# A change to a kernel

A Trainium2 kernel in raw Bass. Each change is traced through the code before it is run; then its result is given, and at the end why.

## The inputs

From the reference program:

~~~python
kernel_name = 'mk_xattn_ffn_d1_seqx_r4_185b08'
~~~

The reference program's inputs, by name, type and shape:

~~~text
x: float32 [8, 512, 256]
ctx_1024: float32 [8, 512, 256]
fside_1xSxS2_0: float32 [1, 512, 512]
mask_BxS2_bk0: bool [8, 512]
L0_xattn_in_proj_w: float32 [768, 256]
L0_xattn_in_proj_b: float32 [768]
L0_xattn_out_proj_w: float32 [256, 256]
L0_xattn_out_proj_b: float32 [256]
L0_ffn_w_gate: float32 [704, 256]
L0_ffn_w_up: float32 [704, 256]
L0_ffn_w_down: float32 [256, 704]
~~~

## The kernel

This version passes the check below. Parts that the changes do not touch are left out, as marked.

~~~python
from contextlib import ExitStack
import concourse.bass as bass
from concourse import mybir
P = 128
F32 = mybir.dt.float32
F32R = mybir.dt.float32r
U32 = mybir.dt.uint32
U8 = mybir.dt.uint8
ALU = mybir.AluOpType
ACT = mybir.ActivationFunctionType
AX = mybir.AxisListType
H, D = 16, 16
# ... lines 13 to 20 left out
def xattn_ffn(nc, x, ctx, bias, mask, w_in, b_in, w_out, b_out, w_gate, w_up, w_down, out):
    B, S, E = x.shape
    I = w_gate.shape[0]
    NT = S // P
    EC = E // P
# ... lines 26 to 37 left out
    RING = 13
# ... lines 39 to 44 left out
    with cx:
        def sb(name, shape, dt=F32):
            return cx.enter_context(nc.sbuf_tensor(name, shape, dt))
        def sem(name):
            return cx.enter_context(nc.semaphore(name))
        ident = sb("ident", [P, P])
# ... lines 51 to 70 left out
        prob = cut(RING, S)
# ... lines 72 to 76 left out
        ctx_n = cut(NT, E)
        xnT = cut(EC, S)
# ... lines 79 to 81 left out
        vv = cut(EC, SC, 8 * VW + 2 * D - VW + 1)
        v_hold = cut(SC, 8, D)
        O_sb = cut(S)
        O_n = cut(NT, E)
        oT = cut(EC, S)
        at_w_dn = used[0]
        w_dnT = cut(IC, E)
        w_outT = cut(EC, E)
        bv_bc = cut(E)
# ... lines 91 to 100 stand in the diff
        rstd = sb("rstd", [P, NT])
        stats2 = sb("stats2", [P, 2, 6])
        mean_var_b = sb("mean_var_b", [P, NT, 2])
        neg_ident = sb("neg_ident", [P, P], F32R)
        var_eps2 = sb("var_eps2", [P, NT])
        mask_u8 = sb("mask_u8", [P, S], U8)
# ... lines 107 to 112 stand in the diff
        GU = 2 * I
        w_gu_high = stack[:, (2 * N_OCT - 3) % SLOTS, :, :, :].rearrange("p x k s -> p (x k s)")[:, 0:EC * GU].rearrange("p (c n) -> p c n", c=EC)
        kv_hl = sb("kv_hl", [P, 4 * EC * S], F32R)
        ctxT_high, ctxT_low, w_kv_high, w_kv_low = (
            kv_hl[:, i * EC * S:(i + 1) * EC * S].rearrange("p (c s) -> p c s", c=EC) for i in range(4))
        assert 2 * E == S and EC * GU <= 4 * EC * S
        w_gu_low = kv_hl[:, 0:EC * GU].rearrange("p (c n) -> p c n", c=EC)
# ... lines 120 to 160 left out
        psum = cx.enter_context(nc.psum_tensor("psum", [P, 8, 512], F32))
        ps_score, ps_O = psum[:, 0:3, :], psum[:, 6, :]
        ps_T = (psum[:, 3, :], psum[:, 7, :])
        M0, M1 = psum[:, 4, :], psum[:, 5, :]
        DRAIN_T = [psum[:, (0, 2, 1)[i % 3], :] for i in range(8)]
# ... lines 166 to 168 left out
        x0_in, xnext_in, xrest_in, x2_in, w_in_sem, w_out_sem, ctx_in, mask_in, small_in = (
            sem(n) for n in ("x0_in", "xnext_in", "xrest_in", "x2_in", "w_in", "w_out", "ctx_in", "mask_in", "small_in"))
# ... lines 171 to 174 left out
        wT_ready, wk_high, wk_low = sem("wT_ready"), sem("wk_high"), sem("wk_low")
        wv_high, wv_low = sem("wv_high"), sem("wv_low")
        woT_ready, woT_taken = sem("woT_ready"), sem("woT_taken")
# ... lines 178 to 186 left out
        k_ready, k_taken = sem("k_ready"), sem("k_taken")
        v_ready, v_taken, v_moved = sem("v_ready"), sem("v_taken"), sem("v_moved")
        o_ready, o_taken = sem("o_ready"), sem("o_taken")
        q_high, q_low = sem("q_high"), sem("q_low")
# ... lines 191 to 196 stand in the diff
        stats_step, meanvar_ready = sem("stats_step"), sem("meanvar_ready")
        vareps_step, rstd_ready = sem("vareps_step"), sem("rstd_ready")
        xn_ready = sem("xn_ready")
        xbo_ready = sem("xbo_ready")
# ... lines 201 to 222 left out
        def wait(eng, s, value):
            if isinstance(value, int) and value <= 0:
                return
            eng.wait_ge(s, value)
# ... lines 227 to 229 left out
        def plain(eng):
            eng.sem_inc(waited, 1)
# ... lines 232 to 256 left out
        WEIGHTS_AT = {8: (0, M0), 10: (1, M0), 12: (2, M0), 16: (3, M1), 21: (4, M0), 23: (5, M0), 25: (6, M0), 28: (7, M1),
# ... lines 258 to 266 left out
        def ffn_loop(eng, step, start=-2):
# ... lines 268 to 273 left out
            with eng.Fori(lo // UNROLL, hi // UNROLL) as group:
# ... lines 275 to 279 left out
            return not isinstance(m, int) or 0 <= m < ROWS
        def one(m):
            return bass.ds(m, 1)
        def blocks(a):
# ... lines 284 to 298 stand in the diff
            sp.dma_start(ctx_n[:, :, :], ctx_v[:, 0]).then_inc(ctx_in, 16)
            w_in_v = w_in.rearrange("(c p) e -> p c e", p=P)
            sp.dma_start(w_nat[:, 0:4, :], w_in_v[:, 0:4, :]).then_inc(w_in_sem, 16)
            with nc.allow_non_contiguous_dma(reason="biases, 4 bytes a row"):
                sp.dma_start(b_qk[:, :], b_in[0:2 * E].rearrange("(c p) -> p c", p=P)).then_inc(small_in, 16)
            sp.dma_start(bv_bc, b_in[2 * E:3 * E].rearrange("(o e) -> o e", o=1).to_broadcast([P, E])).then_inc(small_in, 16)
            sp.dma_start(bo_bc, b_out.rearrange("(o e) -> o e", o=1).to_broadcast([P, E])).then_inc(small_in, 16)
            sp.dma_start(mask_u8[:, :], mask[0:1, :].to_broadcast([P, S])).then_inc(mask_in, 16)
            for tt in range(NT):
                sp.dma_start(bias_m[:, tt, :], bias_v[:, tt, :]).then_inc(bias_in[tt], 16)
            sp.dma_start(w_nat[:, 4:6, :], w_in_v[:, 4:6, :]).then_inc(w_out_sem, 16)
            sp.dma_start(w_nat[:, 6:8, :], w_out.rearrange("(c p) e -> p c e", p=P)).then_inc(w_out_sem, 16)
# ... lines 311 to 325 left out
            def planes_of(m, qk, high_low, ready, done, split):
                for part in range(2):
                    wait(sp, ready[part], m + 1)
                    for i in split[part]:
                        sp.dma_start(planes[:, qk, i], high_low[:, part, :].bitcast(F32)).then_inc(done, 16)
            def planes_q(m):
                planes_of(m, 0, q_hl, (q_high, q_low), q_plane, ((0, 1), (2,)))
            def planes_k(m):
                planes_of(m, 1, k_hl, (k_high, k_low), k_plane, ((0, 2), (1,)))
            heads = planes.rearrange("(x r) k i d s -> r k (i d) x s", r=2)
            def stack_quad(m, h, qk):
                slot = (2 * m + h) % SLOTS
                for r in range(2):
                    sp.dma_start(stack[64 * r:64 * r + 48, slot, :, 2 if qk else r, :].bitcast(F32),
                                 heads[r, qk, :, 2 * h:2 * h + 2]).then_inc(stacked[slot], 16)
            def stack_octet(m):
                wait(sp, q_plane, 48 * (m + 1))
                wait(sp, k_plane, 48 * (m + 1))
                for h in range(2):
                    wait(sp, score_ready, STEPS * (2 * m + h - SLOTS + 1))
# ... lines 346 to 368 stand in the diff
            planes_free(0)
            planes_q(1)
            def bias_again(b, tt):
                sp.wait_ge(biased, b * 2 * TILES + TILES + 2 * (8 + 2 * tt + 2))
                sp.dma_start(bias_m[:, tt, :], bias_v[:, tt, :]).then_inc(bias_in[tt], 16)
            def body(b):
                last = is_last(b)
                planes_k(2 * b + 1)
                if last:
                    sp.wait_ge(k_low, N_OCT)
                    weights_in(range(5, 6))
                stack_octet(2 * b + 1)
                if not last:
                    wait(sp, maskneg_ready, b + 1)
                    sp.dma_start(mask_u8[:, :], mask[one(b + 1), :].to_broadcast([P, S])).then_inc(mask_in, 16)
                if is_first(b):
                    sp.dma_start(x1[:, 3 * NT:ROWS, :], x_v[:, 3 * NT:ROWS, :]).then_inc(xrest_in, 16)
                if not last:
# ... lines 387 to 400 left out
                    if not has_next2(b):
                        sp.wait_ge(q_ready, N_OCT)
                        sp.wait_ge(q_low, N_OCT)
# ... lines 404 to 418 left out
        def _(pool):
            pool.memset(ident[:, :], 0.0).then_inc(const_step, 1)
# ... lines 421 to 425 left out
            def rstd_of(bp):
                pool.wait_ge(meanvar_ready, 4 * (bp + 1))
                pool.tensor_tensor(var_eps[:, :], mean_var[:, :, 1], eps_t[:, :], ALU.add).then_inc(vareps_step, 1)
                pool.wait_ge(vareps_step, bp + 1)
                pool.tensor_tensor(rstd[:, :], var_eps[:, :], neg_half[:, :], ALU.pow).then_inc(rstd_ready, 1)
            def rstd2_of(b):
                pool.wait_ge(meanvar2_ready, 4 * (b + 1))
                pool.tensor_tensor(var_eps2[:, :], mean_var_b[:, :, 1], eps_t[:, :], ALU.add).then_inc(vareps2_step, 1)
# ... lines 434 to 436 left out
            def add_bo(bp, half):
                pool.wait_ge(xn_ready, 4 * (bp + 1))
                rows = x1[:, bass.ds(bp * NT + 2 * half, 2), :]
                pool.tensor_tensor(rows, rows, bo_bc.unsqueeze(1).to_broadcast([P, 2, E]), ALU.add).then_inc(xbo_ready, 1)
            def low_q(m):
                pool.wait_ge(q_high, m + 1)
                pool.tensor_tensor(ql, q32, qh.bitcast(F32), ALU.subtract).then_inc(q_low, 1)
            def low_k(m):
                pool.wait_ge(k_high, m + 1)
                pool.tensor_tensor(kl, k32, kh.bitcast(F32), ALU.subtract).then_inc(k_low, 1)
            def bias_of(b, tt):
                pool.wait_ge(maskneg_ready, b + 1)
                pool.wait_ge(bias_in[tt], 16 * (b + 1))
                pool.tensor_tensor(bias_m[:, tt, :], bias_m[:, tt, :], mask_neg, ALU.add).then_inc(bias_ready, 1)
            def move_v(b):
                pool.wait_ge(v_taken, 2 * b + 2)
                wait(pool, pv_ready, 8 * b)
                dst = vv[:, 1, :, 0:8 * VW].rearrange("p c (h m) -> p c h m", m=VW)[:, :, :, 0:D]
                bv = bv_bc[:, P:2 * P].rearrange("p (h d) -> p h d", d=D)
                pool.tensor_tensor(dst, v_hold, bv.unsqueeze(1).to_broadcast([P, SC, 8, D]), ALU.add).then_inc(v_moved, 1)
            def less_max(n, s, r):
                slot = (TILES * n + 2 * s + r) % RING
                pool.wait_ge(biased, TILES * n + 2 * s + r + 1)
                pool.tensor_tensor(prob[:, slot, :], prob[:, slot, :], neg_max[:, slot:slot + 1].to_broadcast([P, S]),
                                   ALU.subtract).then_inc(less_pool, 1)
            def weights_scale(z):
                pool.wait_ge(gw_max, z + 1)
                wait(pool, gw_q, z - 3)
                pool.tensor_scalar(w_s[:, z % 4, :], w_am[:, z % 4, :], -1.0 / 6.0, -MIN_SCALE, ALU.mult, ALU.min)
                pool.tensor_scalar(w_r[:, z % 4, :], w_am[:, z % 4, :], TIE_DOWN / 6.0, MIN_SCALE, ALU.mult, ALU.max).then_inc(gw_scaled, 1)
            def weights_piece(z):
# ... lines 468 to 489 stand in the diff
                    n, o, s = place(b, S_)
                    for r in range(2):
                        if not by_act(n, s, r):
                            less_max(n, s, r)
                    if S_ == 5 and first:
                        low_q(1)
                    if S_ == (6 if first else 1):
# ... lines 497 to 504 stand in the diff
                        rstd_of(b + 2)
                    if S_ == 13 and not last:
                        low_q(2 * b + 2)
                    if S_ == 17 and not last:
                        low_k(2 * b + 2)
                    if S_ in ((24, 26) if first else (19, 21)) and has_next2(b):
                        add_bo(b + 2, S_ // 26 if first else S_ // 20)
                    if S_ == 26 and not first:
# ... lines 513 to 523 left out
            def step(n, par):
# ... lines 525 to 532 left out
                pool.tensor_tensor(blocks(f_hq[:, par, 0:I]), blocks(f_hu), spread(f_s[:, 1 - par, 0:NHB], NHB),
                                   ALU.mult).then_inc(fhq_ready, 1)
            ffn_loop(pool, step)
        @block.scalar
        def _(act):
            def maskneg(b):
                act.wait_ge(mask_in, 16 * (b + 1))
                wait(act, bias_ready, 4 * b)
                act.activation(mask_neg, mask_u8[:, :], ACT.Copy, scale=MASKED).then_inc(maskneg_ready, 1)
            def take_tx(bp, i, src):
                act.wait_ge(tx_ready, 2 * bp + i + 1)
                act.activation(xnT[:, i, :], src, ACT.Copy).then_inc(tx_taken, 1)
            def take_tc(bp, i, src):
                act.wait_ge(tc_ready, 2 * bp + i + 1)
                act.activation(ctxT_high[:, i, :], src, ACT.Copy).then_inc(tc_taken, 1)
            def take_q(m, o, src):
                act.wait_ge(q_ready, m + 1)
                wait(act, q_low, m)
                act.activation(q32, src, ACT.Identity, bias=b_q4[:, o:o + 1], scale=SCALE).then_inc(q_taken, 1)
            def take_k(m, o, src):
                act.wait_ge(k_ready, m + 1)
                wait(act, k_low, m)
                act.activation(k32, src, ACT.Identity, bias=b_qk[:, EC + o:EC + o + 1]).then_inc(k_taken, 1)
            def take_O(n, h):
                act.wait_ge(pv_ready, 4 * n + 2 * h + 2)
                wait(act, ot_ready, 2 * n + h)
                act.activation(O_sb, ps_O, ACT.Copy).then_inc(O_taken, 1)
            def take_oT(m, o, src):
                act.wait_ge(oT_ready, m + 1)
                wait(act, o_ready, m - o)
                act.activation(oT[:, o, :], src, ACT.Copy).then_inc(oT_taken, 1)
            def weights_abs(z):
                act.wait_ge(gw_mul, z + 1)
                wait(act, gw_y, z if z < 3 else z - 1)
                act.activation(wt(z), wq(z), ACT.Abs, scale=PULL).then_inc(gw_abs, 1)
            def take_weights(z, bank):
# ... lines 569 to 571 left out
                if g < 2:
                    act.wait_ge(score_ready, TILES * (N_OCT - 1))
                    cols = min(2 * P, I - m * P)
                    act.activation(w_gu_high[:, :, g * I + m * P:g * I + m * P + cols], src[:, :, 0:cols], ACT.Copy).then_inc(gwT_taken, 1)
                elif m < IC - 2:
                    act.activation(w_dnT[:, m:m + 2, :], src, ACT.Copy).then_inc(gwT_taken, 1)
                else:
                    act.activation(w_dnT[:, m, :], src[:, 0, :], ACT.Copy)
                    act.activation(w_dnT[0:ILAST, m + 1, :], src[0:ILAST, 1, :], ACT.Copy).then_inc(gwT_taken, 1)
            def exp_tile(n, s, r):
                u, (h, kk, tt) = s // 4, parts(s)
# ... lines 583 to 585 left out
                act.activation(probT[:, u % 2, 2 * kk + r, :, (tt % 2) * P:(tt % 2 + 1) * P], src.rearrange("p (c t) -> p c t", c=SC),
                               ACT.Exp, scale=1.0 if by_act(n, s, r) else -1.0).then_inc(exp_ready, 1)
            def less_max(n, s, r):
                slot = (TILES * n + 2 * s + r) % RING
                act.wait_ge(biased, TILES * n + 2 * s + r + 1)
                act.activation(prob[:, slot, :], prob[:, slot, :], ACT.Identity, bias=neg_max[:, slot:slot + 1],
                               scale=-1.0).then_inc(less_act, 1)
            for i in range(2):
                take_tc(0, i, psum[:, 4 + i, :])
            act.wait_ge(wT_ready, 2)
# ... lines 596 to 614 stand in the diff
            def step(b, S_):
                first, last = is_first(b), is_last(b)
                drain = b == B
                if S_ % 8 == 0:
                    n, o, s = place(b, S_ - 16)
                    if exists(n):
                        take_O(n, s // 8)
                n, o, s = place(b, S_ - T_LAG)
                late = exists(n)
# ... lines 624 to 630 stand in the diff
                    if S_ == 10 and not last:
                        take_tc(b + 1, 0, M1)
                    if S_ == 12 and not last:
                        take_q(2 * b + 2, 0, M0)
                    if S_ == 12 and not last:
                        take_tc(b + 1, 1, M1)
                    if S_ == 15 and not first:
                        take_oT(2 * b - 1, 1, M0)
                    if S_ == 16 and not last:
                        take_k(2 * b + 2, 0, M1)
# ... lines 641 to 660 left out
            def x_norm(m, par):
# ... lines 662 to 671 left out
                act.activation(f_xc, x1[:, one(m), :].rearrange("p o e -> p (o e)"), ACT.Identity,
                               bias=neg_mean2[:, one(m)]).then_inc(fxc_ready, 1)
                act.wait_ge(fxc_ready, m + 1)
                wait(act, fxy_ready, m - 1)
                act.activation(f_xn[:, par, :], f_xc, ACT.Copy, scale=rstd2[:, one(m)]).then_inc(fxn_ready, 1)
            def x_high(m, par):
                act.wait_ge(fxT_ready, m + 1)
                wait(act, fgu_ready, m - 1)
                act.activation(f_xqT_high[:, par, :, :], ps_x[:, 0:E].rearrange("p (c t) -> p c t", c=EC),
                               ACT.Copy).then_inc(fxT_taken, 1)
            def x_low(m, par):
                act.wait_ge(fxlow_made, m + 1)
                act.activation(f_xqT_low[:, par, :, :], ps_x[:, 0:E].rearrange("p (c t) -> p c t", c=EC),
                               ACT.Copy).then_inc(fxlow_ready, 1)
            def x_abs(m, par):
                act.wait_ge(fxy_ready, m + 1)
                wait(act, fxd_ready, m)
                act.activation(f_xa, f_xy[:, par, :], ACT.Abs, scale=PULL).then_inc(fxa_ready, 1)
            def ffn_step(n, par):
                m = n - 3
                if live(m):
                    act.wait_ge(fhT_ready, m + 1)
                    wait(act, fdn_ready, m - 1)
                    act.activation(f_hqT[:, 1 - par, :, :].rearrange("p c t -> p (c t)"), ps_h[:, 0:IC * P], ACT.Copy).then_inc(fhT_taken, 1)
# ... lines 696 to 706 left out
                if live(m):
                    act.wait_ge(fhy_ready, m + 1)
                    wait(act, fhd_ready, m)
                    act.activation(f_ha, f_hy[:, 1 - par, :], ACT.Abs, scale=PULL).then_inc(fha_ready, 1)
# ... lines 711 to 729 left out
        def _(dve):
# ... lines 731 to 739 left out
            def layernorm_apply(bp, tiles):
                dve.wait_ge(rstd_ready, bp + 1)
                dve.wait_ge(meanvar_ready, 4 * bp + 4)
                wait(dve, tx_ready, 2 * bp)
                for tt in tiles:
                    dve.tensor_scalar(xn[:, tt, :], x1[:, one(bp * NT + tt), :].rearrange("p o e -> p (o e)"), mean_var[:, tt, 0:1],
                                      rstd[:, tt:tt + 1], ALU.subtract, ALU.mult).then_inc(xn_ready, 1)
            def high_q(m):
                dve.wait_ge(q_taken, m + 1)
                wait(dve, q_plane, 48 * m)
                dve.tensor_copy(qh, q32).then_inc(q_high, 1)
            def high_k(m):
                dve.wait_ge(k_taken, m + 1)
                wait(dve, k_plane, 48 * m)
                dve.tensor_copy(kh, k32).then_inc(k_high, 1)
            def low_tc(bp, i, bank):
                dve.wait_ge(tc_taken, 2 * bp + i + 1)
                dve.tensor_tensor(ctxT_low[:, i, :], bank, ctxT_high[:, i, :].bitcast(F32), ALU.subtract).then_inc(tc_low, 1)
# ... lines 758 to 766 left out
            def normalise(m, o, h, src):
                quad = 2 * m + h
                dve.wait_ge(ot_ready, quad + 1)
                v = src.rearrange("p (t j m) -> p t j m", t=NT, j=4)
                dve.reciprocal(inv_sum[:, :, :], v[:, :, :, D]).then_inc(inv_ready, 1)
                dve.wait_ge(inv_ready, quad + 1)
                col = o * P + h * 4 * D
                dve.tensor_tensor(O_n[:, :, col:col + 4 * D].rearrange("p t (j d) -> p t j d", d=D), v[:, :, :, 0:D],
                                  inv_sum[:, :, :].unsqueeze(3).to_broadcast([P, NT, 4, D]), ALU.mult).then_inc(ot_taken, 1)
            def take_out(b, i, src):
                dve.wait_ge(o_ready, 2 * b + i + 1)
                dve.wait_ge(xbo_ready, 2 * (b + 1))
                rows = x1[:, bass.ds(b * NT + 2 * i, 2), :].rearrange("p t e -> p (t e)")
                dve.tensor_tensor(rows, src, rows, ALU.add).then_inc(o_taken, 1)
            def out_stats(b, i):
# ... lines 782 to 789 left out
                if i == 1:
                    dve.wait_ge(meanvar2_ready, 4 * (b + 1))
                    dve.tensor_scalar(neg_mean2[:, bass.ds(b * NT, NT)], mean_var_b[:, :, 0], -1.0, None, ALU.mult).then_inc(mv2_copied, 1)
            def weights_low(z, bank):
# ... lines 794 to 798 left out
                dve.tensor_tensor(w_gu_low[:, :, c0:c0 + cols], bank.rearrange("p (c n) -> p c n", c=2)[:, :, 0:cols],
                                  w_gu_high[:, :, c0:c0 + cols].bitcast(F32), ALU.subtract).then_inc(gw_low, 1)
            def weights_max(z):
                dve.wait_ge(g_in[z % 6], loads_of(z))
                wait(dve, gw_scaled, z - 3)
                dve.tensor_reduce(w_am[:, z % 4, :], wq(z).rearrange("p (n k) -> p n k", k=BLOCK), op=ALU.max, axis=AX.X,
                                  apply_absolute_value=True).then_inc(gw_max, 1)
            def weights_over(z):
# ... lines 807 to 810 left out
                dve.tensor_tensor(v, v, w_r[:, z % 4, :].unsqueeze(2).to_broadcast([P, WPC // BLOCK, BLOCK]), ALU.mult).then_inc(gw_mul, 1)
            def weights_round(z):
                y = wq(z)
                dve.wait_ge(gw_abs, z + 1)
                dve.scalar_tensor_tensor(y, wt(z), MAGIC, y, ALU.max, ALU.add).then_inc(gw_up, 1)
                dve.wait_ge(gw_up, z + 1)
# ... lines 817 to 822 stand in the diff
            for i in range(2):
                low_tc(0, i, psum[:, 4 + i, :])
# ... lines 825 to 842 stand in the diff
                h, kk, tt = parts(s)
                t = TILES * n + 2 * s + r
                slot = (TILES * n + 2 * s + r) % RING
                dve.wait_ge(score_ready, t + 1)
                if o == 0 and s < 8:
                    dve.wait_ge(bias_ready, 4 * b + tt + 1)
                wait(dve, T_ready, t - RING + 1)
                dve.tensor_tensor_reduce(out=prob[:, slot, :], in0=ps_score[:, SCORE_BANK[2 * S_ + r], :], in1=bias_m[:, tt, :], scale=-1.0,
                                         scalar=BIG, op0=ALU.add, op1=ALU.min,
                                         accum_out=neg_max[:, slot:slot + 1]).then_inc(biased, 1)
            def body(b):
                first, last = is_first(b), is_last(b)
# ... lines 855 to 861 stand in the diff
                    if S_ == 3 and not first:
                        normalise(2 * b - 1, 1, 0, M1)
                    if S_ in (4, 8):
                        take_v(b, S_ // 4 - 1, (M0, M1)[S_ // 4 - 1])
                    if S_ == (11 if last else 13) and not first:
                        normalise(2 * b - 1, 1, 1, M1 if last else M0)
                    if S_ == 13 and not last:
                        high_q(2 * b + 2)
                    if S_ == 17 and not last:
                        high_k(2 * b + 2)
                    if S_ in (19, 27):
                        normalise(2 * b, 0, S_ // 27, M1)
                    if S_ in (20, 24) and not first:
                        take_out(b - 1, S_ // 24, (M0, M1)[S_ // 24])
# ... lines 876 to 881 stand in the diff
                        stats_at, apply_at = ((15, 16, 17, 18), (21, 22)) if first else ((5, 6, 7, 9), (14, 15))
                        if b < 2 and S_ == stats_at[0]:
                            dve.wait_ge((x2_in, xrest_in)[b], 16)
                        if S_ in stats_at:
                            layernorm_stats(b + 2, [stats_at.index(S_)])
                        if S_ in apply_at:
                            i = 2 * apply_at.index(S_)
                            layernorm_apply(b + 2, (i, i + 1))
                    if S_ in (21, 25) and not first:
# ... lines 891 to 901 left out
            def step(n, par):
# ... lines 903 to 905 left out
                if live(mh):
# ... lines 907 to 909 left out
                    dve.tensor_tensor(f_h, f_sil[:, 1 - par, :], ps_gu[:, I:2 * I], ALU.mult).then_inc(fh_ready, 1)
# ... lines 911 to 914 left out
                if live(mh):
                    dve.wait_ge(fh_ready, mh + 1)
                    dve.tensor_reduce(ps_am[:, 0:NHB], blocks(f_h), op=ALU.max, axis=AX.X, apply_absolute_value=True).then_inc(fhm_ready, 1)
                if live(mt):
                    dve.wait_ge(fxa_ready, mt + 1)
                    dve.scalar_tensor_tensor(f_xt, f_xa, MAGIC, f_xy[:, 1 - par, :], ALU.max, ALU.add).then_inc(fxu_ready, 1)
                if lo < hi:
# ... lines 922 to 928 left out
                    dve.tensor_scalar(f_r[:, lo:hi], ps_am[:, lo:hi], TIE_DOWN / 6.0, MIN_SCALE, ALU.mult, ALU.max).then_inc(fsr_ready, 1)
                if live(mt):
                    dve.wait_ge(fxu_ready, mt + 1)
                    dve.scalar_tensor_tensor(f_xt, f_xa, MAGIC, f_xt, ALU.max, ALU.subtract).then_inc(fxd_ready, 1)
# ... lines 933 to 935 left out
                if live(mt):
                    dve.wait_ge(fxd_ready, mt + 1)
                    wait(dve, fxT_ready, mt - 1)
                    dve.tensor_tensor(blocks(f_xq[:, 1 - par, :]), blocks(f_xt), spread(f_s[:, 1 - par, NHB:NHB + NXB], NXB),
                                      ALU.mult).then_inc(fxq_ready, 1)
                if live(mo):
# ... lines 942 to 944 left out
                    dve.tensor_tensor(f_out[:, par, :], ps_y[:, par, :], x1[:, one(mo), :].rearrange("p o e -> p (o e)"),
                                      ALU.add).then_inc(fout_ready, 1)
                if live(m2):
                    dve.wait_ge(fha_ready, m2 + 1)
                    wait(dve, fhq_ready, m2)
                    dve.scalar_tensor_tensor(f_hu, f_ha, MAGIC, f_hy[:, par, :], ALU.max, ALU.add).then_inc(fhu_ready, 1)
                if live(mx):
# ... lines 952 to 954 left out
                    dve.tensor_tensor(blocks(f_xy[:, par, :]), blocks(f_xn[:, par, :]), spread(f_r[:, NHB:NHB + NXB], NXB),
                                      ALU.mult).then_inc(fxy_ready, 1)
                if live(m2):
                    dve.wait_ge(fhu_ready, m2 + 1)
                    dve.scalar_tensor_tensor(f_hu, f_ha, MAGIC, f_hu, ALU.max, ALU.subtract).then_inc(fhd_ready, 1)
                if live(mh):
                    dve.wait_ge(fr_ready, n + 3)
                    wait(dve, fha_ready, mh - 1)
                    dve.tensor_tensor(blocks(f_hy[:, 1 - par, :]), blocks(f_h), spread(f_r[:, 0:NHB], NHB), ALU.mult).then_inc(fhy_ready, 1)
# ... lines 964 to 974 left out
        def _(pe):
            def transposes(out_, in_):
                return pe.transpose(out_, in_, ident[:, :])
# ... lines 978 to 987 left out
            def make_qk(which, o, piece, bank, ready):
                if which == 0:
                    h, c = piece // 2, piece % 2
                    cols = slice(h * 2 * P, (h + 1) * 2 * P)
                    last = pe.matmul(bank[:, cols], w_qT[:, c, o * P:(o + 1) * P], xnT[:, c, cols], start=c == 0, stop=c == EC - 1)
                else:
                    for j in ((0, 1), (2,), (3, 4), (5,))[piece]:
                        c = j // 3
                        w, y = ((w_kv_high, ctxT_high), (w_kv_high, ctxT_low), (w_kv_low, ctxT_high))[j % 3]
                        last = pe.matmul(bank, w[:, c, o * P:(o + 1) * P], y[:, c, :], start=j == 0, stop=j == 5)
                if piece == 3:
                    last.then_inc(ready, 1)
# ... lines 1000 to 1008 left out
            def make_ot(quad, bank):
                pe.wait_ge(O_taken, quad + 1)
# ... lines 1011 to 1025 left out
            def make_weights(z, bank):
# ... lines 1027 to 1029 left out
                for c in range(2):
                    for i in range(2):
                        rows = min(P, I - (m + i) * P)
                        if g < 2:
                            last = pe.transpose(bank[:, c * 2 * P + i * P:c * 2 * P + i * P + rows],
                                                nat[0:rows, i, c * P:(c + 1) * P], ident[0:rows, 0:rows])
                        else:
                            last = pe.transpose(bank[0:rows, i * 2 * P + c * P:i * 2 * P + (c + 1) * P],
                                                nat[:, c, i * P:i * P + rows], ident[:, :])
                last.then_inc(gwT_ready, 1)
            def weights_free(z):
                pe.wait_ge(gwT_taken, z + 1)
                wait(pe, gw_low, lows_of(z + 1))
            def scores(b, S_, r):
                n, o, s = place(b, S_)
# ... lines 1045 to 1051 stand in the diff
                          stack[:, quad % SLOTS, kk, 2, :], start=True, stop=True).then_inc(score_ready, 1)
            def transpose_tile(b, S_, r):
                n, o, s = place(b, S_ - T_LAG)
                if not exists(n):
                    return
                t = TILES * n + 2 * s + r
                bank = ps_T[r]
                if b == B:
                    i = 2 * S_ + r
                    bank = DRAIN_T[i]
# ... lines 1062 to 1071 left out
            def values(b, S_):
# ... lines 1073 to 1076 left out
                h, half = u // 2, u % 2
# ... lines 1078 to 1088 left out
                for j in range(4):
                    col = (4 * h + j) * VW
                    last = pe.matmul(ps_O[32 * j:32 * j + 32, half * 2 * P:(half + 1) * 2 * P], vv[:, o, c, col:col + 2 * D],
# ... lines 1092 to 1094 left out
            def heavy(b, S_, pos):
                first, last = is_first(b), is_last(b)
                w, piece = S_ // 4, S_ % 4
                if w == 3:
                    if last or piece < 2:
                        return
                    piece = 2 * (piece - 2) + pos
                    if piece == 0:
# ... lines 1103 to 1114 stand in the diff
                    make_v(0, piece, M0)
                elif w == 1:
                    if piece == 0:
                        if first:
                            pe.wait_ge(k_taken, 2)
                        else:
                            pe.wait_ge(ot_taken, 4 * b - 1)
                    make_v(1, piece, M1)
                elif w == 2 and not last:
                    if piece == 0:
                        pe.wait_ge(tx_taken, 2 * b + 4)
                    make_qk(0, 0, piece, M0, q_ready)
                elif w == 4 and not first:
# ... lines 1128 to 1130 left out
                elif w == 5 and not first:
                    if piece == 0:
                        pe.wait_ge(ot_taken, 4 * b + 1)
                    make_out(1, piece, M1)
                elif w == 6 and not last:
                    if piece == 0:
                        if first:
                            pe.wait_ge(q_taken, 3)
                        else:
                            pe.wait_ge(o_taken, 2 * b - 1)
                    make_qk(0, 1, piece, M0, q_ready)
                elif w == 7 and not last:
                    if piece == 0:
                        pe.wait_ge(ot_taken, 4 * b + 2)
# ... lines 1145 to 1150 stand in the diff
                if S_ in (5, 6) and not last:
                    if S_ == 5:
                        pe.wait_ge(v_taken, 2 * b + 1)
                    else:
                        pe.wait_ge(tx_taken, 2 * b + 3)
                    make_tx(b + 1, S_ - 5, M0)
                if S_ == 9 and not last:
                    pe.wait_ge(v_taken, 2 * b + 2)
                    make_tc(b + 1, 0, M1)
                if S_ == 11 and not last:
                    pe.wait_ge(tc_low, 2 * b + 3)
                    make_tc(b + 1, 1, M1)
                if S_ == (10 if last else 12) and not first:
# ... lines 1164 to 1172 left out
                if S_ == 18:
                    if last:
                        weights_free(3)
                    else:
                        pe.wait_ge(k_taken, 2 * b + 3)
# ... lines 1178 to 1190 left out
                if last and S_ in WEIGHTS_AT:
                    z, bank = WEIGHTS_AT[S_]
# ... lines 1193 to 1200 left out
                    elif z == 8:
# ... lines 1202 to 1204 left out
                    make_weights(z, bank)
            pe.wait_ge(ident_ready, 1)
            pe.wait_ge(ctx_in, 16)
            for i in range(2):
                make_tc(0, i, psum[:, 4 + i, :])
            pe.wait_ge(w_in_sem, 16)
            for c in range(EC):
                for m in range(4):
                    last = transposes(psum[:, c, m * P:(m + 1) * P], w_nat[:, m, c * P:(c + 1) * P])
# ... lines 1214 to 1240 stand in the diff
                    transpose_tile(b, S_, 0)
                    heavy(b, S_, 0)
                    scores(b, S_, 1)
                    transpose_tile(b, S_, 1)
# ... lines 1245 to 1336 left out
~~~

## The check

Each version is built for the chip and then run in the instruction-level simulator with its race detector on. The run must end, and the outputs must be finite and agree with the reference within bounds. A version can fail by a data race, a semaphore race, a deadlock, NaN or inf, wrong values, a read of memory that it has not written, or a refusal by the build. The simulator fills memory that was never written with NaN and refuses most reads of bytes that still belong to an earlier tile.

## Change 1, to the kernel above

~~~diff
--- before.py
+++ after.py
@@ -91,10 +91,15 @@
         bo_bc = cut(E)
         w_qT = att[:, at_w_dn:at_w_dn + EC * E].rearrange("p (c e) -> p c e", c=EC)
         w_nat = probT.rearrange("p a b c d -> p (a b c d)")[:, 0:8 * E].rearrange("p (c e) -> p c e", c=8)
+        k_rest = prob[:, RING - 2:RING, :]
+        sel = k_rest[:, 0, 0:2 * P].rearrange("p (x m) -> p x m", x=2)
         neg_max = sb("neg_max", [P, RING])
         inv_sum = sb("inv_sum", [P, NT, 4])
         b_qk = sb("b_qk", [P, 4])
         b_q4 = sb("b_q4", [P, EC])
+        row_is = sb("row_is", [P, 4])
+        k_low_row, k_sign = row_is[:, 1:2], sb("k_sign", [P, 1])
+        b_k4, b_k4_low = sb("b_k4", [P, 2]), sb("b_k4_low", [P, 2])
         stats = sb("stats", [P, NT, 6])
         mean_var = sb("mean_var", [P, NT, 2])
         var_eps = sb("var_eps", [P, NT])
@@ -107,6 +112,7 @@
         q_hl = sb("q_hl", [P, 2, S], F32R)
         k_hl = sb("k_hl", [P, 2, S], F32R)
         qh, ql, kh, kl = q_hl[:, 0, :], q_hl[:, 1, :], k_hl[:, 0, :], k_hl[:, 1, :]
+        w_first_k = k_hl.rearrange("p a (x c m) -> p a x c m", x=2, c=EC)
         SLOTS = 3
         stack = sb("stack", [P, SLOTS, 2, 3, S], F32R)
         planes = nc.dram_tensor("qk_planes", [8, 2, 3, D, S], F32, kind="Internal").ap()
@@ -191,6 +197,10 @@
         k_high, k_low = sem("k_high"), sem("k_low")
         stacked = [sem(f"stacked{i}") for i in range(SLOTS)]
         stack_zero, stack_zero2 = sem("stack_zero"), sem("stack_zero2")
+        first_in = [sem(f"first_in{i}") for i in range(2)]
+        sel_made, wf_high, wf_low = sem("sel_made"), sem("wf_high"), sem("wf_low")
+        rows_step, bk_made, bk_ready = sem("rows_step"), sem("bk_made"), sem("bk_ready")
+        kp_ready, kp_high, kp_rest, kp_stacked = sem("kp_ready"), sem("kp_high"), sem("kp_rest"), sem("kp_stacked")
         q_plane, k_plane = sem("q_plane"), sem("k_plane")
         bias_ready = sem("bias_ready")
         maskneg_ready = sem("maskneg_ready")
@@ -284,15 +294,21 @@
             return a.rearrange("p (n k) -> p n k", k=BLOCK)
         def spread(a, n):
             return a.unsqueeze(2).to_broadcast([P, n, BLOCK])
-        def first_rows(eng, qk, part, rows):
+        def first_rows(eng, kk, part, rows):
             for i in rows:
-                for kk in range(2):
-                    for r in range(2):
-                        head = 2 * kk + r
-                        eng.dma_start(stack[64 * r + D * i:64 * r + D * (i + 1), 0, kk, 2 if qk else r, :].bitcast(F32),
-                                      (q_hl, k_hl)[qk][D * head:D * (head + 1), part, :].bitcast(F32)).then_inc(stacked[0], 16)
+                for r in range(2):
+                    head = 2 * kk + r
+                    eng.dma_start(stack[64 * r + D * i:64 * r + D * (i + 1), 0, kk, r, :].bitcast(F32),
+                                  q_hl[D * head:D * (head + 1), part, :].bitcast(F32)).then_inc(first_in[kk], 16)
+        def first_quad_in(eng):
+            for kk in range(2):
+                eng.wait_ge(first_in[kk], 96)
         def stacked_count(quad):
-            return 64 * (quad // SLOTS + 1) + (320 if quad % SLOTS == 0 else 0)
+            return 64 * (quad // SLOTS + (1 if quad % SLOTS else 0))
+        def stack_rows(a, kk):
+            return a[:, 2 * D * kk:2 * D * (kk + 1)].rearrange("p (r d) -> p r d", r=2).unsqueeze(2).to_broadcast([P, 2, 4, D])
+        def in_rows(a):
+            return a.rearrange("p (r i d) -> p r i d", r=2, i=4)
         @block.sync
         def _(sp):
             sp.dma_start(x1[:, 0:NT, :], x_v[:, 0:NT, :]).then_inc(x0_in, 16)
@@ -346,23 +362,24 @@
                     for qk in range(2):
                         stack_quad(m, h, qk)
             def planes_free(m):
-                for h in range(2):
+                if m == 0:
+                    first_quad_in(sp)
+                for h in range(0 if m else 1, 2):
                     sp.wait_ge(stacked[(2 * m + h) % SLOTS], stacked_count(2 * m + h))
             def ctx_of(bp):
                 sp.dma_start(ctx_n[:, :, :], ctx_v[:, one(bp)].rearrange("p o t e -> p (o t) e")).then_inc(ctx_in, 16)
             sp.dma_start(x1[:, NT:2 * NT, :], x_v[:, NT:2 * NT, :]).then_inc(xnext_in, 16)
-            sp.wait_ge(k_high, 1)
+            sp.wait_ge(q_high, 1)
             sp.wait_ge(stack_zero, 1)
-            first_rows(sp, 1, 0, (0, 2))
-            sp.wait_ge(q_high, 1)
-            first_rows(sp, 0, 0, (0, 1))
+            for kk in range(2):
+                first_rows(sp, kk, 0, (0, 1))
+            planes_q(0)
             planes_k(0)
-            planes_q(0)
+            sp.wait_ge(q_plane, 48)
+            sp.wait_ge(stack_zero2, 2)
+            stack_quad(0, 1, 0)
             sp.wait_ge(k_plane, 48)
-            sp.wait_ge(stack_zero2, 2)
             stack_quad(0, 1, 1)
-            sp.wait_ge(q_plane, 48)
-            stack_quad(0, 1, 0)
             sp.wait_ge(tc_ready, 2)
             ctx_of(1)
             sp.dma_start(x1[:, 2 * NT:3 * NT, :], x_v[:, 2 * NT:3 * NT, :]).then_inc(x2_in, 16)
@@ -468,22 +485,20 @@
                 y = wq(z).rearrange("p (n k) -> p n k", k=BLOCK)
                 pool.wait_ge(gw_y, z + 1)
                 pool.tensor_tensor(y, y, w_s[:, z % 4, :].unsqueeze(2).to_broadcast([P, WPC // BLOCK, BLOCK]), ALU.mult).then_inc(gw_q, 1)
-            pool.memset(stack[:, 0, :, :, :].bitcast(F32), 0.0).then_inc(stack_zero, 1)
+            pool.memset(stack[:, 0, :, 0:2, :].bitcast(F32), 0.0).then_inc(stack_zero, 1)
             rstd_of(0)
             pool.memset(vv, 0.0).then_inc(const_step, 1)
             pool.wait_ge(const_step, 4)
             for o in range(EC):
                 pool.memset(vv[:, o, :, 0:8 * VW].rearrange("p c (h m) -> p c h m", m=VW)[:, :, :, D:VW], 1.0).then_inc(vv_zero, 1)
             pool.memset(w_dnT[:, IC - 1, :], 0.0).then_inc(vv_zero, 1)
-            low_k(0)
             low_q(0)
             for tt in range(NT):
                 bias_of(0, tt)
                 if tt == 1:
+                    low_k(0)
                     rstd_of(1)
             pool.wait_ge(small_in, 48)
-            for half in range(2):
-                add_bo(0, half)
             def body(b):
                 first, last = is_first(b), is_last(b)
                 for S_ in range(2 * STEPS):
@@ -497,8 +512,8 @@
                         low_k(2 * b + 1)
                     if S_ in (1, 3) and not first:
                         bias_of(b, 2 + S_ // 2)
-                    if S_ in (6, 7) and first:
-                        add_bo(1, S_ - 6)
+                    if S_ in (6, 7, 10, 11) and first:
+                        add_bo(0 if S_ < 8 else 1, S_ % 4 - 2)
                     if S_ == 9:
                         move_v(b)
                     if S_ == (19 if first else 10) and has_next2(b):
@@ -596,19 +611,32 @@
             for c in range(EC):
                 act.activation(w_qT[:, c, :], psum[:, c, 0:E], ACT.Copy)
                 act.activation(w_kv_high[:, c, 0:E], psum[:, c, E:2 * E], ACT.Copy).then_inc(wk_high, 1)
+            act.wait_ge(wk_high, 2)
+            for kk in range(2):
+                for c in range(EC):
+                    last = act.activation(in_rows(w_first_k[:, 0, kk, c, :]), stack_rows(w_kv_high[:, c, 0:P].bitcast(F32), kk), ACT.Copy)
+                last.then_inc(wf_high, 1)
             for i in range(2):
                 take_tx(0, i, (psum[:, 3, :], psum[:, 7, :])[i])
             maskneg(0)
+            def rest_of_k(kk):
+                act.wait_ge(kp_high, kk + 1)
+                act.activation(k_rest[:, kk, :], stack[:, 0, kk, 2, :].bitcast(F32), ACT.Identity, bias=b_k4_low[:, kk:kk + 1],
+                               scale=k_sign[:, 0:1]).then_inc(kp_rest, 1)
+            act.wait_ge(bk_ready, 1)
+            act.wait_ge(kp_ready, 1)
+            act.activation(stack[:, 0, 0, 2, :], psum[:, 6, :], ACT.Identity, bias=b_k4[:, 0:1]).then_inc(kp_high, 1)
+            rest_of_k(0)
             act.wait_ge(bq_ready, 1)
+            take_q(0, 0, psum[:, 0, :])
+            rest_of_k(1)
+            act.wait_ge(q_low, 1)
+            act.wait_ge(stack_zero, 1)
+            first_rows(act, 0, 1, (2,))
             take_k(0, 0, psum[:, 6, :])
-            take_q(0, 0, psum[:, 0, :])
-            act.wait_ge(k_low, 1)
-            act.wait_ge(stack_zero, 1)
-            first_rows(act, 1, 1, (1,))
-            act.wait_ge(q_low, 1)
-            first_rows(act, 0, 1, (2,))
+            first_rows(act, 1, 1, (2,))
             act.wait_ge(woT_ready, 1)
-            act.activation(w_kv_high[:, :, E:2 * E], psum[:, 1, :].rearrange("p (c e) -> p c e", c=EC), ACT.Copy).then_inc(wv_high, 1)
+            act.activation(w_kv_high[:, :, E:2 * E], psum[:, 7, :].rearrange("p (c e) -> p c e", c=EC), ACT.Copy).then_inc(wv_high, 1)
             act.wait_ge(woT_ready, 2)
             act.activation(w_outT.rearrange("p c e -> p (c e)"), psum[:, 3, :], ACT.Copy).then_inc(woT_taken, 1)
             take_q(1, 1, M0)
@@ -624,7 +652,7 @@
                 if late:
                     exp_tile(n, s, 0)
                 if not drain:
-                    if S_ == 0:
+                    if S_ == (2 if first else 0):
                         take_k(2 * b + 1, 1, M1)
                     if S_ in (6, 7) and not last:
                         take_tx(b + 1, S_ - 6, M0)
@@ -817,6 +845,13 @@
                 dve.scalar_tensor_tensor(y, wt(z), MAGIC, y, ALU.max, ALU.subtract).then_inc(gw_y, 1)
             dve.memset(stack[:, 1, :, :, :].bitcast(F32), 0.0).then_inc(stack_zero2, 1)
             dve.wait_ge(ident_ready, 1)
+            for kk in range(2):
+                dve.tensor_copy(in_rows(sel[:, kk, :]), stack_rows(ident, kk)).then_inc(sel_made, 1)
+            dve.tensor_reduce(row_is[:, :], ident.rearrange("p (r i d) -> p i r d", r=2, i=4), op=ALU.add, axis=AX.XY).then_inc(rows_step, 1)
+            dve.wait_ge(rows_step, 1)
+            dve.tensor_tensor(k_sign[:, :], row_is[:, 0:1], row_is[:, 2:3], ALU.add).then_inc(rows_step, 1)
+            dve.wait_ge(rows_step, 2)
+            dve.tensor_tensor(k_sign[:, :], k_sign[:, :], k_low_row, ALU.subtract).then_inc(rows_step, 1)
             dve.tensor_scalar(neg_ident[:, :], ident[:, :], -1.0, None, ALU.mult).then_inc(neg_ident_ready, 1)
             dve.wait_ge(x0_in, 16)
             layernorm_stats(0, (0, 1, 2, 3))
@@ -825,18 +860,31 @@
             layernorm_apply(0, (0, 1, 2, 3))
             dve.wait_ge(small_in, 48)
             dve.tensor_scalar(b_q4[:, :], b_qk[:, 0:EC], SCALE, None, ALU.mult).then_inc(bq_ready, 1)
+            dve.wait_ge(bk_made, 1)
+            dve.tensor_copy(b_k4[:, :], psum[:, 2, 0:2])
+            dve.wait_ge(rows_step, 3)
+            dve.tensor_scalar(b_k4_low[:, :], psum[:, 2, 0:2], k_low_row, None, ALU.mult).then_inc(bk_ready, 1)
             for c in range(EC):
                 dve.wait_ge(wk_high, c + 1)
                 dve.tensor_tensor(w_kv_low[:, c, 0:E], psum[:, c, E:2 * E], w_kv_high[:, c, 0:E].bitcast(F32), ALU.subtract).then_inc(wk_low, 1)
+            dve.wait_ge(wk_low, 2)
+            for kk in range(2):
+                for c in range(EC):
+                    last = dve.tensor_copy(in_rows(w_first_k[:, 1, kk, c, :]), stack_rows(w_kv_low[:, c, 0:P].bitcast(F32), kk))
+                last.then_inc(wf_low, 1)
             dve.memset(stack[:, 2, :, :, :].bitcast(F32), 0.0).then_inc(stack_zero2, 1)
-            high_k(0)
+            def stack_k(kk, bank):
+                dve.wait_ge(kp_rest, kk + 1)
+                dve.scalar_tensor_tensor(stack[:, 0, kk, 2, :], bank, k_low_row, k_rest[:, kk, :], ALU.mult, ALU.add).then_inc(kp_stacked, 1)
+            stack_k(0, psum[:, 6, :])
             high_q(0)
+            dve.wait_ge(kp_ready, 2)
+            dve.tensor_scalar(stack[:, 0, 1, 2, :], psum[:, 2, :], b_k4[:, 1:2], None, ALU.add).then_inc(kp_high, 1)
+            stack_k(1, psum[:, 2, :])
             dve.wait_ge(xnext_in, 16)
             layernorm_stats(1, (0, 1, 2, 3))
-            dve.wait_ge(wv_high, 1)
-            dve.tensor_tensor(w_kv_low[:, :, E:2 * E], psum[:, 1, :].rearrange("p (c e) -> p c e", c=EC), w_kv_high[:, :, E:2 * E].bitcast(F32),
-                              ALU.subtract).then_inc(wv_low, 1)
-            layernorm_apply(1, (0, 1, 2, 3))
+            high_k(0)
+            dve.wait_ge(kp_stacked, 2)
             dve.wait_ge(vv_zero, EC + 1)
             def less_scores(b, S_, r):
                 n, o, s = place(b, S_)
@@ -855,7 +903,7 @@
                 for S_ in range(2 * STEPS):
                     less_scores(b, S_, 0)
                     if S_ == 5 and first:
-                        dve.wait_ge(stacked[0], stacked_count(0))
+                        first_quad_in(dve)
                         high_q(1)
                     if S_ == (6 if first else 1):
                         high_k(2 * b + 1)
@@ -876,6 +924,12 @@
                     if S_ == 29 and not last:
                         high_q(2 * b + 3)
                     less_scores(b, S_, 1)
+                    if first and S_ == 0:
+                        dve.wait_ge(wv_high, 1)
+                        dve.tensor_tensor(w_kv_low[:, :, E:2 * E], psum[:, 7, :].rearrange("p (c e) -> p c e", c=EC),
+                                          w_kv_high[:, :, E:2 * E].bitcast(F32), ALU.subtract).then_inc(wv_low, 1)
+                    if first and S_ == 4:
+                        layernorm_apply(1, (0, 1, 2, 3))
                     if S_ in (10, 12) and not last:
                         low_tc(b + 1, S_ // 12, M1)
                     if has_next2(b):
@@ -1045,7 +1099,10 @@
                 h, kk, tt = parts(s)
                 quad = 2 * n + h
                 j = 2 * S_ + r
-                if s % 8 == 0 and r == 0:
+                if quad == 0 and s < 2 and r == 0:
+                    pe.wait_ge(first_in[s], 96)
+                    pe.wait_ge(kp_stacked, s + 1)
+                elif s % 8 == 0 and r == 0:
                     pe.wait_ge(stacked[quad % SLOTS], stacked_count(quad))
                 wait(pe, biased, b * 2 * TILES + j - back_of(j) + 1)
                 pe.matmul(ps_score[:, SCORE_BANK[j], :], stack[:, quad % SLOTS, kk, r, tt * P:(tt + 1) * P],
@@ -1103,12 +1160,13 @@
                         pe.wait_ge(tc_low, 2 * b + 4)
                     make_qk(1, 0, piece, M1, k_ready)
                     return
-                if pos:
+                if pos != (1 if first and w == 0 else 0):
                     return
                 if w == 0:
                     if piece == 0:
                         pe.wait_ge(tc_low, 2 * b + 2)
                         if first:
+                            pe.wait_ge(wv_low, 1)
                             pe.wait_ge(q_taken, 2)
                         else:
                             pe.wait_ge(oT_taken, 2 * b - 1)
@@ -1145,6 +1203,12 @@
                     make_qk(1, 1, piece, M1, k_ready)
             def light(b, S_):
                 first, last = is_first(b), is_last(b)
+                if S_ == 1 and first:
+                    for piece in range(4):
+                        make_qk(1, 1, piece, M1, k_ready)
+                if S_ == 3 and first:
+                    pe.wait_ge(woT_taken, 1)
+                    pe.wait_ge(k_taken, 1)
                 if S_ == 2 and not first:
                     pe.wait_ge(k_taken, 2 * b + 2)
                     make_ot(4 * b - 2, M1)
@@ -1214,27 +1278,39 @@
                 last.then_inc(wT_ready, 1)
             for i in range(2):
                 make_tx(0, i, (psum[:, 3, :], psum[:, 7, :])[i])
+            def make_first_k(kk, bank):
+                pe.wait_ge(wf_high, kk + 1)
+                pe.wait_ge(wf_low, kk + 1)
+                for j in range(6):
+                    c = j // 3
+                    w, y = ((0, ctxT_high), (0, ctxT_low), (1, ctxT_high))[j % 3]
+                    last = pe.matmul(bank, w_first_k[:, w, kk, c, :], y[:, c, :], start=j == 0, stop=j == 5)
+                last.then_inc(kp_ready, 1)
+            pe.wait_ge(small_in, 48)
+            pe.wait_ge(sel_made, 2)
+            for kk in range(2):
+                last = pe.matmul(psum[:, 2, kk:kk + 1], sel[:, kk, :], b_qk[:, EC:EC + 1], start=True, stop=True)
+            last.then_inc(bk_made, 1)
             pe.wait_ge(wk_low, 2)
             pe.wait_ge(tc_low, 2)
-            for piece in range(4):
-                make_qk(1, 0, piece, psum[:, 6, :], k_ready)
+            make_first_k(0, psum[:, 6, :])
             pe.wait_ge(tx_taken, 2)
             for piece in range(4):
                 make_qk(0, 0, piece, psum[:, 0, :], q_ready)
+            pe.wait_ge(bk_ready, 1)
+            make_first_k(1, psum[:, 2, :])
+            pe.wait_ge(kp_stacked, 1)
+            for piece in range(4):
+                make_qk(1, 0, piece, psum[:, 6, :], k_ready)
             pe.wait_ge(w_out_sem, 32)
             for g in range(2):
                 for c in range(EC):
                     for m in range(2):
-                        last = transposes(psum[:, 1 + 2 * g, c * E + m * P:c * E + (m + 1) * P], w_nat[:, 4 + 2 * g + m, c * P:(c + 1) * P])
+                        last = transposes(psum[:, (7, 3)[g], c * E + m * P:c * E + (m + 1) * P], w_nat[:, 4 + 2 * g + m, c * P:(c + 1) * P])
                 last.then_inc(woT_ready, 1)
             for piece in range(4):
                 make_qk(0, 1, piece, M0, q_ready)
-            for piece in range(4):
-                make_qk(1, 1, piece, M1, k_ready)
             pe.wait_ge(q_taken, 1)
-            pe.wait_ge(k_taken, 1)
-            pe.wait_ge(woT_taken, 1)
-            pe.wait_ge(wv_low, 1)
             def body(b):
                 for S_ in range(2 * STEPS):
                     scores(b, S_, 0)
~~~

### Trace

1. Hunks in order.
- Allocations: `k_rest` and `sel` view prob slots 11 and 12. `row_is`, `k_sign`, `b_k4` and `b_k4_low` are new. `w_first_k` views `k_hl`.
- Semaphores: `first_in[2]`, `sel_made`, `wf_*`, `rows_step`, `bk_*` and `kp_*`.
- `first_rows` now carries only q. `stacked_count` loses its +320.
- SP: q rows and planes go first, k afterwards.
- Pool: the memset covers columns 0:2 of slot 0, `low_k(0)` moves later, and `add_bo` moves to steps 6, 7, 10, 11.
- ACT: fills `w_first_k` high, writes k high for kk=0, runs `rest_of_k`, and reads V weights from bank 7. `take_k(1)` moves to step 2.
- DVE: selectors, biases, low weights, `stack_k`, and later `wv_low` and `layernorm_apply(1)`.
- PE: new score waits, `make_first_k`, bias matmuls in bank 2, woT in bank 7, and `make_qk(1,1)` at step 1.

2. Do the new k rows hold the right values? A partition is 64r+16i+d. `stack_rows` takes columns 32kk+16r+d, head 2kk+r, repeated over i, which matches the `head` of `first_rows`. `row_is[p,i]` is 1 when p is in block i. `k_sign` is row0+row2-row1: +1, -1, +1, 0. For i=0 and i=2: bank*0 + high + 0 = high. For i=1: bank + (b - high) = low. For i=3: 0. The old layout was k high in 0 and 2 and low in 1, with q high in 0 and 1 and low in 2. The values agree. Column 2 of slot 0 needs no memset, since all 128 partitions are written for both kk, and block 3 stays 0 for later quads.

3. Bias. `sel.T @ b_qk[:, EC:EC+1]` selects the same channels into bank 2, columns 0 and 1. Both use start=True. By the Trainium skill's PSUM page such a start clears bits and not data, so column 0 survives the second one. DVE reads after `bk_made`. `b_k4_low` multiplies by `k_low_row` after `rows_step` 3. ACT waits for `bk_ready`, which follows the copy to `b_k4` on DVE and also covers `k_sign`.

4. `sel` lies in prob slot 11, where `rest_of_k(0)` writes. Is the PE read finished? PE `bk_made` leads to DVE `bk_ready`, then ACT: ordered. `less_scores` at t=11 and t=12 writes the slots much later on DVE, after the wait for `kp_stacked` 2.

5. `w_first_k` shares bytes with kh and kl. Its size is 2·2·2·128 = 1024 elements, equal to 2·512. `high_k(0)` waits `k_taken` 1, which follows `k_ready` 1, issued by PE after `make_first_k(1)`. The Trainium skill's TensorE page says matmuls complete in program order, so the readers are done. `low_k(0)` follows `k_high`.

6. Startup hand-offs, as a cycle check. PE sends bk_made, then first_k(0) (needs wf_high 1 and wf_low 1), giving kp_ready 1. ACT gives kp_high 1 and kp_rest 1. DVE `stack_k(0)` gives kp_stacked 1. Meanwhile PE makes q into bank 0, then first_k(1) into bank 2 after `bk_ready`. ACT `take_q(0)` lets DVE do `high_q(0)`. DVE then waits kp_ready 2 and gives kp_high 2. ACT gives kp_rest 2, and DVE gives kp_stacked 2. No leg waits on a later one. `kp_high` has two incrementing engines, but the DVE increment follows kp_rest 1, so ACT's first wait was already met by its own increment.

7. Continuing: ACT waits `q_low` 1. Pool's `low_q(0)` precedes its biases and needs only `q_high` 1. `take_k(0)` needs k_ready 1, which needs kp_stacked 1. DVE `high_k(0)` comes after `layernorm_stats(1)`, which needs nothing from Pool's blocked `low_k(0)`. Pool has issued bias_of 0 and 1 and then waits in `low_k(0)`, with `rstd_of(1)` behind it. This closes.

8. Banks. Bank 6: ACT's read precedes kp_rest 1, and DVE's read gives kp_stacked 1 before PE rewrites it. Bank 7: `tx_taken` 2 precedes woT. ACT and then DVE read it, and PE waits `wv_low` 1 in heavy at step 0, pos 1. Bank 3 waits `woT_taken` at step 3. T_LAG and the start of `values` are not printed, but the step-3 placement of these waits fits a lag above it. Bank 0: `q_taken` 1. Bank 1: its last reader is `wk_low` 2.

9. Bank 2 is read by `stack_k(1)`. Can a score reach it first? s=1, r=0 is j=2 and waits `kp_stacked` 2. j=0 and j=1 wait only for 1, so they must use banks 0 and 1. SCORE_BANK is not printed, so this is a residual risk.

10. Is `first_in[s]` the proper index, that is kk = s%2? `bias_again` frees tt after 2*(8+2*tt+2) tiles, hence tt = (s%8)//2 and kk = s%2. Each `first_in` gets SP 2 rows·2·16 = 64 plus ACT 1·2·16 = 32, giving 96.

11. `stacked_count`: quads 0, 1, 2, 3, 4, 6 give 0, 64, 64, 64, 128, 128. Slot 0 gets its first 64 from quad 3 and slot 1 gets 64 from `stack_quad(0,1,*)`, two calls of 32. Correct. `planes_free(0)` waits first_in and stacked[1]. `high_q(1)` waits first_in on DVE plus `q_plane` 48, so no DMA still reads `q_hl`. The ACT DMAs wait q_low and stack_zero.

12. Body moves. PE step 1 makes k(1) in bank 5, after tc_low 2. ACT takes it at step 2, waiting k_low 1. Heavy w=1 waits `k_taken` 2 at step 4, and DVE `high_k(1)` follows at step 6. V pieces at pos 1 of steps 0 to 3 follow wv_low and q_taken 2. DVE makes wv_low after both step-0 scores, which PE issues before its wait. `take_v` at step 4 can be met.

13. `layernorm_apply(1)` at step 4 waits rstd_ready 2 and tx_ready 2. `make_tx(1)` on PE comes at step 5. `add_bo`: step 6 is (0,0), 7 is (0,1), 10 is (1,0), 11 is (1,1). The latter pair needs xn_ready 8, given at step 4, so x1 is not altered before normalisation. `take_out(0)` waits xbo_ready 2.

14. Legality. The views have at most three free dims. Scalars are fp32 [P,1]. `scalar_tensor_tensor` has one PSUM input. Pool touches no PSUM. The new F32R matmul operands are written as F32R by ACT and DVE. The new tiles are a few bytes per partition.

15. No fault appears. The riskiest new access is the first score in bank 2 against DVE's `stack_k(1)`, closed by `pe.wait_ge(kp_stacked, s + 1)` provided that j=0 and j=1 avoid bank 2. The forecast is a pass.

Verdict before the run: it passes the check (chance of passing: 81 in 100).

### Result

The version passed the check. It also gave the right result on a Trainium2 chip.

## Why change 1 passed

A near version deadlocked:

~~~text
DeadlockException: Deadlock detected!
simulate(): machine quiescent with 17 timeline(s) still parked — deadlock:
  core 0 I-100: parked on SemWait { wait: SyncWait { sync_type: semaphore, id: 152, ant_name: Some("q_high"), wait_mode: sem_ge_imm, wait_value: Some(2), wait_reg: None }, receive_overhead_ns: 0 }
  core 0 I-1764: parked on SemWait { wait: SyncWait { sync_type: semaphore, id: 145, ant_name: Some("k_ready"), wait_mode: sem_ge_imm, wait_value: Some(2), wait_reg: None }, receive_overhead_ns: 4 }
[cut]
~~~

From that version to this one:

~~~diff
--- before.py
+++ after.py
@@ -1161,5 +1161,5 @@
                     make_qk(1, 0, piece, M1, k_ready)
                     return
-                if pos:
+                if pos != (1 if first and w == 0 else 0):
                     return
                 if w == 0:
~~~

The fragile place is the new wait for V's low weights. Change 1 moves the `wv_low` subtraction on DVE from the preamble to after `less_scores(b, S_, 1)` in step 0, and moves PE's `pe.wait_ge(wv_low, 1)` from its preamble into `heavy`. `less_scores` with r=1 waits `score_ready` 2, and `scores(b, S_, 1)` signals that. PE's printed order is `scores` r=0, `transpose_tile`, `heavy(b, S_, 0)`, `scores(b, S_, 1)`.

With `if pos:`, as in the near version, PE waits at pos 0 for `wv_low` 1. DVE cannot produce it before `score_ready` 2, which stands behind PE's own wait, so the two block each other.

The message fits as fallout. `k_ready` 2 is likely ACT's `take_k` at step 2, fed by `make_qk(1, 1, ...)` in `light` at step 1. `q_high` 2 is likely a consumer of `high_q(1)` at DVE step 5. The printed part does not show the PE or DVE wait itself.

`if pos != (1 if first and w == 0 else 0):` sends this work to pos 1, after both score issues, though the pos-1 call is in left-out lines. The rule, that an in-order queue must not wait for something its own later instruction enables, follows from the code's waits. The chip run passed too.

The trace in hindsight. The forecast was right. Step 12 decided it: "DVE makes wv_low after both step-0 scores, which PE issues before its wait" is the very order whose loss deadlocks the near version. The last step ranked bank 2 as riskier, but the pair was closed all the same. The recounts hold: 64 + 32 = 96 on each `first_in`, and 0, 64, 64, 64, 128, 128 for `stacked_count`. Step 9 rested on the unprinted `SCORE_BANK`, step 8 partly on the unprinted `T_LAG`, and step 12 on the unprinted pos-1 call. The pass shows no race there in the simulated run and leaves those lines unseen.

To carry over. When a wait moves from a preamble into an interleaved loop, place it against the producer's new slot, and check that every instruction the producer still needs from the waiting queue is issued before that wait.
